# A change to a kernel

A Trainium2 kernel in raw Bass for eight cores. Each change is traced through the code before it is run; then its result is given, and at the end why.

## The inputs

From the reference program:

~~~python
kernel_name = 'mk_adj_resnorm_d2_adj_r2_43e054'
_drawn_inputs = setup_inputs
def setup_inputs(seed: int=0):
    np.random.seed(seed)
    _w = jnp.asarray
    def _rec_inputs():
        import jax
        import jax.numpy as jnp
        _gk = jax.random.key(seed)
        x = -9.806e-05 + 1 * jax.random.normal(jax.random.fold_in(_gk, 1), (4096, 64), jnp.float32)
        _w = (1.0 + jnp.arange(4096, dtype=jnp.float32)) ** (-0.5)
        _w = _w / _w.mean()
        _pij = jnp.clip(0.00195312 * _w[:, None] * _w[None, :], 0.0, 1.0)
        _a = jax.random.uniform(jax.random.fold_in(_gk, 2), (4096, 4096)) < _pij
        adj = _a.astype(jnp.int32)
        return (x, adj)
    x, adj = _rec_inputs()
    def _L0_gnn_setup():
        import jax, jax.numpy as jnp
        import numpy as np
        ALPHA = 0.2
        NEG_BIG = -9000000000000000.0
        key = jax.random.key(seed)
        k1, k2, k3, k4, k5 = jax.random.split(key, 5)
        N, M, F_in, F_out = (4096, 4096, 64, 64)
        item_embs = jax.random.normal(k1, (N, F_in), dtype=jnp.float32)
        entity_embs = jax.random.normal(k2, (M, F_in), dtype=jnp.float32)
        adj = jax.random.randint(k3, (N, M), 0, 2, dtype=jnp.int32)
        W = jax.random.normal(k4, (F_in, F_out), dtype=jnp.float32)
        a = jax.random.normal(k5, (2 * F_out, 1), dtype=jnp.float32)
        return {'item_embs': item_embs, 'entity_embs': entity_embs, 'adj': adj, 'W': W, 'a': a}
    _L0_gnn_all = _L0_gnn_setup()
    _L0_gnn_in = {k: v for k, v in _L0_gnn_all.items() if k in ('entity_embs', 'W', 'a')}
    del _L0_gnn_all
    def _L1_gnn_setup():
        import jax, jax.numpy as jnp
        import numpy as np
        N = 4096
        F_IN = 64
        F_OUT = 64
        ALPHA = 0.2
        NEG_INF = -9000000000000000.0
        key = jax.random.key(seed)
        k1, k2, k3, k4 = jax.random.split(key, 4)
        h = jax.random.normal(k1, (N, F_IN), dtype=jnp.float32)
        adj = jax.random.randint(k2, (N, N), 0, 2, dtype=jnp.int32)
        W = jax.random.normal(k3, (F_OUT, F_IN), dtype=jnp.float32) * (1.0 / np.sqrt(F_IN))
        a = jax.random.normal(k4, (2 * F_OUT,), dtype=jnp.float32) * (1.0 / np.sqrt(2 * F_OUT))
        return {'h': h, 'adj': adj, 'W': W, 'a': a}
    _L1_gnn_all = _L1_gnn_setup()
    _L1_gnn_in = {k: v for k, v in _L1_gnn_all.items() if k in ('W', 'a')}
    del _L1_gnn_all
    return {'x': x, 'adj': adj, 'L0_gnn_entity_embs': _L0_gnn_in['entity_embs'], 'L0_gnn_W': _L0_gnn_in['W'], 'L0_gnn_a': _L0_gnn_in['a'], 'L1_gnn_W': _L1_gnn_in['W'], 'L1_gnn_a': _L1_gnn_in['a']}
def setup_inputs(seed=0):
    import zlib
    import numpy as np
    out = dict(_drawn_inputs(seed))
    spreads = {}
    factors = {}
    for name, (base, spread) in spreads.items():
        noise = np.random.default_rng([zlib.crc32(name.encode()), seed]).standard_normal(out[name].shape)
        drawn = base * np.exp(spread * noise) if base else spread * noise
        out[name] = jnp.asarray(drawn.astype(out[name].dtype))
    for name, factor in factors.items():
        out[name] = (out[name] * factor).astype(out[name].dtype)
    return out
~~~

## The kernel

This version passes the check below. Parts that the changes do not touch are left out, as marked.

~~~python
from contextlib import ExitStack
import concourse.bass as bass
from concourse import mybir
ALU = mybir.AluOpType
ACT = mybir.ActivationFunctionType
AX = mybir.AxisListType
F32 = mybir.dt.float32
BF16 = mybir.dt.bfloat16
I32 = mybir.dt.int32
P = 128
CORES = 8
QUADS = 4
QUAD = P // QUADS
SLOPE = 0.2
EPS = 1e-5
LN2 = 0.6931471805599453
HEIGHT = 1300.0
LARGE = 3e38
BIG = 2.0 ** 60
UNIT = 1.0 / BIG
MASKED = 112.0
WINDOWS = 8
WINDOW = 160.0
TOP = 80.0
OWN_GROUP = 5
CHUNKS = 4
def two_attention_layers(nc, adj, entities, nodes, nodes_T, weights_of_layers, out):
    _, T, F = nodes.shape
    N = T * P
    B = out.shape[0]
    GT = B // P
    G = N // B
    CT = T // CHUNKS
    HALF = P // 2
    OWN = slice(OWN_GROUP * GT, (OWN_GROUP + 1) * GT)
    QUERIES, KEYS = 0, 1
    SLOTS = 3
    BANKS = 5
    PROBS = 20
    STEPS = (G + 1) * T
    FIRST, LAST = G, G + 1
    SPLIT = (OWN_GROUP + 1) * GT
    TILES = (range(T), range(SPLIT), range(SPLIT, T))
    TURN_AT, KEEP_ATTENDED_AT, KEEP_DEN_AT, TURN_DEN_AT = 4, 8, 8, 8
    LATE = (0, 1, G - 1)
    DEN_AT = 17
    GUARD_SUMS_AT, KEEP_SUMS_AT, TURN_GUARD_AT = 16, 20, 20
    GUARD_AT = (17, 24)
    S_AT, KEEP_S_AT = (16, 24), (20, 28)
    U_AT, KEEP_U_AT = (24, 28), (27, 31)
    SUM_AT = 4
    OWN_ROWS_AT, OWN_AT = 15, 16
    EXP_NEG_AT = 25
    WEIGHTS_AT = 15
    OTHERS_AT = (5, 7, 9, 11, 13, 15, 17, 19, 21)
    ATTENDED_ROWS_AT, ROWS_AT = T - 1, (5, 10)
    LAST_ACC_AT, LAST_DEN_AT = 2, 4
    LAST_ROWS_AT, LAST_AT = (3, 7), 9
    LAST_EXP_NEG_AT, LAST_SQUARES_AT, LAST_WEIGHTS_AT = 8, 10, 14
    LAST_SUMS_AT, LAST_KEEP_SUMS_AT, LAST_TURN_AT, LAST_GUARD_AT = 16, 20, 20, 21
    with ExitStack() as ctx:
        def sb(name, shape, dt):
            return ctx.enter_context(nc.sbuf_tensor(name, shape, dt))
        def bank(name, shape):
            return ctx.enter_context(nc.psum_tensor(name, shape, F32))
        def sem(name):
            return ctx.enter_context(nc.semaphore(name))
        edges = sb("edges", [P, SLOTS, T, B], BF16)
        values = [sb("values0", [P, T, F], F32), sb("values1", [P, T, F], F32)]
        x = sb("x", [P, T, F], F32)
        halves = sb("halves", [P, T // 2, F], F32)
        probs = sb("probs", [P, PROBS, B], F32)
        s_row = sb("s_row", [P, 2, B], F32)
        u_rows = sb("u_rows", [P, 2, B], BF16)
        u_wide = sb("u_wide", [P, GT, P], BF16)
        u_whole = sb("u_whole", [P, GT], F32)
        acc_sb = sb("acc_sb", [P, GT, P], F32)
        sums_sb = sb("sums_sb", [P, GT, P], F32)
        attended = sb("attended", [P, 2, GT, P], F32)
        tmp_a = sb("tmp_a", [P, GT, F], F32)
        tmp_b = sb("tmp_b", [P, GT, F], F32)
        nodes_T_sb = sb("nodes_T_sb", [P, B], F32)
        query_weights = sb("query_weights", [P, P], F32)
        diag = sb("diag", [P, B], F32)
        ident = sb("ident", [P, P], F32)
        ident_b = sb("ident_b", [P, P], BF16)
        ones_b = sb("ones_b", [P, P], BF16)
        shift = sb("shift", [P, 2], F32)
        ones = sb("ones", [P, P], F32)
        half = sb("half", [P, 1], F32)
        half_neg = sb("half_neg", [P, GT], F32)
        window_at = sb("window_at", [P, WINDOWS], F32)
        window_log = sb("window_log", [P, 3, WINDOWS], F32)
        w_sb = sb("w_sb", [P, 3 * F + 4], F32)
        w0T_sb, w1_sb = (w_sb[0:F, i * F:(i + 1) * F] for i in range(2))
        w1T_sb = w_sb[:, 2 * F:3 * F]
        a_sb = w_sb[0:F, 3 * F:].rearrange("f (l c) -> f l c", l=2)
        a_rep = sb("a_rep", [F, 2, 2, P], F32)
        w_all = sb("w_all", [P, 2, 2, F], F32)
        w_squares = sb("w_squares", [P, F], F32)
        value_sum = sb("value_sum", [P, 2, F], F32)
        sum_T = sb("sum_T", [F, P], F32)
        d_col = sb("d_col", [P, 2, T], F32)
        nd8_col = sb("nd8_col", [P, 2, T], F32)
        s_col = sb("s_col", [P, T + GT], F32)
        s8_col = sb("s8_col", [P, GT], F32)
        s_over = sb("s_over", [P, T + GT], F32)
        s_rest = sb("s_rest", [P, T + GT], F32)
        ends = sb("ends", [P, 2], F32)
        end_max = sb("end_max", [2, 1], F32)
        end_diag = sb("end_diag", [2, 2], F32)
        span = sb("span", [P, 2, 7], F32)
        z_col = sb("z_col", [P, 2, T], F32)
        z_all = sb("z_all", [P, T, WINDOWS], F32)
        z_new = sb("z_new", [P, GT, WINDOWS], F32)
        guard_weights = sb("guard_weights", [P, 2, T, WINDOWS], BF16)
        den_ones = sb("den_ones", [P, WINDOWS + 1], F32)
        key_sum = sb("key_sum", [P, F], F32)
        found = sb("found", [P, GT, WINDOWS], F32)
        logs = sb("logs", [P, GT, WINDOWS], F32)
        heights = sb("heights", [P, 4, GT], F32)
        u_col = sb("u_col", [P, 2, GT], F32)
        raw_dens = sb("raw_dens", [P, 2, GT], F32)
        last_empty = sb("last_empty", [P, 2, GT], F32)
        last_dens = sb("last_dens", [P, 4, GT], F32)
        last_stats = sb("last_stats", [P, 6, GT], F32)
        pairs_ident = sb("pairs_ident", [P, F], F32)
        den_rows = sb("den_rows", [P, 1], F32)
        key_weight = sb("key_weight", [P, 1], F32)
        parts = sb("parts", [P, 4, GT], F32)
        dens = sb("dens", [P, 3, GT], F32)
        stats = sb("stats", [P, 4, GT], F32)
        score = [bank(f"score{i}", [P, B]) for i in range(BANKS)]
        acc = [bank(f"acc{i}", [P, B]) for i in range(2)]
        sums = bank("sums", [P, B])
        weights_in = sem("weights_in")
        values_in = sem("values_in")
        first_nodes_in = sem("first_nodes_in")
        nodes_in = sem("nodes_in")
        chunk_in = [[sem(f"chunk_in{s}_{c}") for c in range(CHUNKS)] for s in range(SLOTS)]
        nodes_T_in = [sem(f"nodes_T_in{i}") for i in range(2)]
        query_weights_done = sem("query_weights_done")
        query_weights_kept = sem("query_weights_kept")
        rows_spread = sem("rows_spread")
        rows_kept = sem("rows_kept")
        diag_made = sem("diag_made")
        shift0_made = sem("shift0_made")
        u_wide_made = sem("u_wide_made")
        consts_made = sem("consts_made")
        ones_made = sem("ones_made")
        reps_made = sem("reps_made")
        w_done = sem("w_done")
        w_kept = sem("w_kept")
        span1_made = sem("span1_made")
        cols0_made = sem("cols0_made")
        d1_made = sem("d1_made")
        ends_made = sem("ends_made")
        ends_turned = sem("ends_turned")
        end_diag_made = sem("end_diag_made")
        ends_spread = sem("ends_spread")
        ends_kept = sem("ends_kept")
        z0_made = sem("z0_made")
        z1_made = sem("z1_made")
        weights_made = sem("weights_made")
        values_added = sem("values_added")
        sum_T_done = sem("sum_T_done")
        sum_T_kept = sem("sum_T_kept")
        sum_done = sem("sum_done")
        sum_kept = sem("sum_kept")
        primed = sem("primed")
        guard_done = sem("guard_done")
        sums_kept = sem("sums_kept")
        sums_turned = sem("sums_turned")
        guard_read = sem("guard_read")
        scored = sem("scored")
        filled = sem("filled")
        exped = sem("exped")
        used = sem("used")
        counted = sem("counted")
        acc_kept = sem("acc_kept")
        turn_done = sem("turn_done")
        attended_made = sem("attended_made")
        rows_ready = sem("rows_ready")
        rows_summed = sem("rows_summed")
        key_sum_made = sem("key_sum_made")
        den_read = sem("den_read")
        empty_made = sem("empty_made")
        last_empty_made = sem("last_empty_made")
        turners_made = sem("turners_made")
        mean_made = sem("mean_made")
        squared = sem("squared")
        parts_made = sem("parts_made")
        parts_exped = sem("parts_exped")
        den_made = sem("den_made")
        neg_made = sem("neg_made")
        neg_exped = sem("neg_exped")
        spread_var_made = sem("spread_var_made")
        scale_made = sem("scale_made")
        rest_made = sem("rest_made")
        normed = sem("normed")
        stored = sem("stored")
        pool_step = sem("pool_step")
        dve_step = sem("dve_step")
        block = ctx.enter_context(nc.Block())
        def layer_of(n):
            return n // G
        def guard_of(k):
            n, jt = divmod(k, T)
            return n if n < G or jt < SPLIT else LAST
        def first_step(m):
            return m * T if m < LAST else G * T + SPLIT if m == LAST else STEPS
        def part_of(m):
            return max(0, m - G + 1)
        def queries_at(n):
            return slice(n * GT, (n + 1) * GT)
        def edge_slot(n):
            return (n if n < G else OWN_GROUP) % SLOTS
        def edges_come(n):
            return 16 * ((n if n < G else OWN_GROUP) // SLOTS + 1)
        def s_use(n):
            return 2 * n
        def u_use(m):
            return 2 * m + 1 if m < LAST else 2 * G + 2
        def u_cells():
            return u_wide[:, :, :].rearrange("p t (r c) -> p t r c", c=QUAD)
        def window_columns(per_tile, count):
            return per_tile.unsqueeze(2).to_broadcast([P, count, WINDOWS])
        def per_window(row, count):
            return row.unsqueeze(1).to_broadcast([P, count, WINDOWS])
        def wide(column):
            return column.unsqueeze(2).to_broadcast([P, GT, F])
        def over(row, count):
            return row.unsqueeze(1).to_broadcast([P, count, F])
        def guard_bank(m):
            return acc[m % 2] if m - 1 in LATE or m == LAST else sums
        def row_bank(m):
            return acc[1] if m == 0 else acc[m % 2]
        def guard_copy(m):
            return m if m < 2 else 3 if m == 2 else m + 1 if m < FIRST else 10 if m == FIRST else 12
        def den_copy(m):
            return 2 if m == 0 else m + 3 if m < G - 1 else (11, 13, 14)[m - G + 1]
        def sums_out(c):
            return score[0] if c == 14 else acc[(0, 1, 0, 0, 1, 0, 1, 0, 1, 0, 0, 1, 1, 0)[c]]
        def rows_of(g):
            return 3 * g + (g > OWN_GROUP)
        def due(pair, n):
            return pair[n in LATE]
        def turned(m):
            return acc[m % 2][:, B // 2:].rearrange("p (t f) -> p t f", t=GT)
        def turned_den(m):
            return acc[m % 2][:, P:P + GT] if m < LAST else score[0][:, 0:GT]
        def last_room(m):
            rows = attended[:, m % 2, :, :]
            return rows[:, :, 0:F], rows[:, :, F:]
        def by_tile(rows):
            return rows.rearrange("q (t p) -> q t p", t=GT)
        @block.sync
        def _(sp):
            def load_nodes_T(g):
                h = g % 2 * HALF
                sp.dma_start(nodes_T_sb[h:h + HALF, :], nodes_T[g]).then_inc(nodes_T_in[g % 2], 16)
            sp.dma_start(w_sb[:, :], weights_of_layers).then_inc(weights_in, 16)
            sp.dma_start(values[0][:, :, :], entities).then_inc(values_in, 16)
            load_nodes_T(0)
            sp.dma_start(x[:, 0:GT, :], nodes[:, 0:GT, :]).then_inc(first_nodes_in, 16)
            load_nodes_T(1)
            sp.wait_ge(chunk_in[0][CHUNKS - 2], 16)
            sp.dma_start(x[:, GT:T, :], nodes[:, GT:T, :]).then_inc(nodes_in, 16)
            for g in range(2, G):
                sp.wait_ge(rows_spread, s_use(g - 2) + 1)
                load_nodes_T(g)
            sp.wait_ge(normed, G + 1)
            sp.dma_start(out.rearrange("(p t) f -> p t f", t=GT),
                         values[0][:, OWN, :]).then_inc(stored, 16)
            sp.wait_ge(stored, 16)
        @block.gpsimd
        def _(pool):
            steps = [0]
            def mine(ins):
                steps[0] += 1
                ins.then_inc(pool_step, 1)
                pool.wait_ge(pool_step, steps[0])
            def load(g):
                if g >= SLOTS:
                    pool.wait_ge(guard_done, g - SLOTS + 1)
                    pool.wait_ge(scored, T * (g - SLOTS + 1))
                for c in range(CHUNKS):
                    pool.dma_start(edges[:, g % SLOTS, c * CT:(c + 1) * CT, :], adj[g, c]
                                   ).then_inc(chunk_in[g % SLOTS][c], 16)
            def add_values():
                rows, count = values[0], T // 2
                while count >= 1:
                    ins = pool.tensor_tensor(halves[:, 0:count, :], rows[:, 0:count, :],
                                             rows[:, count:2 * count, :], ALU.add)
                    if count == 1:
                        ins.then_inc(values_added, 1)
                    else:
                        mine(ins)
                    rows, count = halves, count // 2
            def bound_keys():
                hi, lo, width, scale = (span[:, 1, i:i + 1] for i in range(4))
                pool.wait_ge(w_kept, 1)
                row, count = w_all[:, 1, KEYS, :], F
                mine(pool.tensor_tensor(w_squares[:, :], row, row, ALU.mult))
                while count > 1:
                    count //= 2
                    mine(pool.tensor_tensor(w_squares[:, 0:count], w_squares[:, 0:count],
                                            w_squares[:, count:2 * count], ALU.add))
                mine(pool.tensor_scalar(lo, w_squares[:, 0:1], 1.02 * F, None, ALU.mult))
                mine(pool.tensor_tensor(hi, lo, half[:, :], ALU.pow))
                mine(pool.tensor_scalar(shift[:, 1:2], hi, (1 + SLOPE) * UNIT, MASKED * UNIT,
                                        ALU.mult, ALU.add))
                mine(pool.tensor_scalar(lo, hi, -1.0, None, ALU.mult))
                mine(pool.tensor_scalar(width, hi, 2.0 / (WINDOW * WINDOWS), 1.0, ALU.mult, ALU.max))
                mine(pool.tensor_tensor(scale, width, half_neg[:, 0:1], ALU.pow))
                mine(pool.tensor_tensor(scale, scale, scale, ALU.mult))
                per_bit, lift, floor = (span[:, 1, i:i + 1] for i in range(4, 7))
                mine(pool.tensor_scalar(per_bit, width, LN2 * 2.0 ** -23, None, ALU.mult))
                mine(pool.tensor_scalar(window_log[:, 2, :], window_log[:, 0, :], width, None, ALU.mult))
                mine(pool.tensor_scalar(lift, width, HEIGHT, hi, ALU.mult, ALU.subtract))
                pool.tensor_tensor(floor, lo, lift, ALU.add).then_inc(span1_made, 1)
                pool.wait_ge(span1_made, 1)
            def summed(ins, count):
                ins.then_inc(rows_ready, 1)
                pool.wait_ge(rows_ready, count)
                pool.wait_ge(rows_summed, count)
            def attend(g):
                here, to = x[:, queries_at(g), :], values[1][:, queries_at(g), :]
                pool.wait_ge(den_made, g + 1)
                pool.wait_ge(sum_kept, 1)
                mine(pool.tensor_tensor(tmp_a[:, :, :], over(value_sum[:, 0, :], GT),
                                        wide(dens[:, 0, :]), ALU.mult))
                pool.tensor_tensor(tmp_a[:, :, :], tmp_a[:, :, :], here, ALU.add
                                   ).then_inc(pool_step, 1)
                steps[0] += 1
                mine(pool.tensor_tensor(tmp_b[:, :, :], attended[:, g % 2, :, 0:F],
                                        attended[:, g % 2, :, F:], ALU.add))
                mine(pool.tensor_tensor(tmp_b[:, :, :], tmp_b[:, :, :], wide(dens[:, 2, :]), ALU.mult))
                pool.tensor_tensor(tmp_b[:, :, :], tmp_b[:, :, :], tmp_a[:, :, :], ALU.add
                                   ).then_inc(neg_made, 1)
                pool.wait_ge(neg_made, g + 1)
                mine(pool.tensor_scalar(to, tmp_b[:, :, :], LARGE, 0.0, ALU.min, ALU.max))
                mine(pool.tensor_tensor(to, to, here, ALU.add))
                pool.wait_ge(neg_exped, g + 1)
                mine(pool.tensor_scalar(tmp_a[:, :, :], tmp_a[:, :, :], 1.0, 0.0, ALU.min, ALU.max))
                pool.tensor_tensor(to, to, tmp_a[:, :, :], ALU.add).then_inc(rows_ready, 1)
            def normalise(g):
                to, at = values[1][:, queries_at(g), :], rows_of(g)
                pool.wait_ge(rows_ready, at + 1)
                pool.wait_ge(rows_summed, at + 1)
                mine(pool.tensor_scalar(stats[:, 1, :], stats[:, 0, :], 1.0 / F, 0.0, ALU.mult, ALU.add))
                mine(pool.tensor_tensor(to, to, wide(stats[:, 1, :]), ALU.subtract))
                summed(pool.tensor_tensor(tmp_b[:, :, :], to, to, ALU.mult), at + 2)
                mine(pool.tensor_scalar(stats[:, 3, :], stats[:, 2, :], 1.0 / F, EPS, ALU.mult,
                                        ALU.add))
                mine(pool.tensor_tensor(stats[:, 1, :], stats[:, 3, :], half_neg[:, :], ALU.pow))
                pool.tensor_tensor(to, to, wide(stats[:, 1, :]), ALU.mult).then_inc(normed, 1)
                pool.wait_ge(normed, g + 1)
# ... lines 359 to 389 left out
            def add_rest():
                rest = halves[:, 0:GT, :]
                pool.wait_ge(last_empty_made, 1)
                pool.wait_ge(sum_kept, 1)
                mine(pool.tensor_tensor(rest, over(value_sum[:, 0, :], GT), wide(last_empty[:, 0, :]),
                                        ALU.mult))
                pool.tensor_tensor(rest, rest, x[:, queries_at(G - 1), :], ALU.add
                                   ).then_inc(rest_made, 1)
            def normalise_last():
                to = values[1][:, queries_at(G - 1), :]
                pool.wait_ge(z1_made, G)
                pool.wait_ge(squared, 1)
                mine(pool.tensor_tensor(to, to, wide(last_stats[:, 1, :]), ALU.add))
                pool.tensor_tensor(to, to, wide(last_stats[:, 4, :]), ALU.mult).then_inc(normed, 1)
                pool.wait_ge(normed, G)
            def take_power(count):
                pool.wait_ge(spread_var_made, count)
                pool.tensor_tensor(last_stats[:, 4, :], last_stats[:, 3, :], half_neg[:, :], ALU.pow
                                   ).then_inc(scale_made, 1)
# ... lines 409 to 441 left out
        def _(act):
            def make_weights0():
                act.wait_ge(z0_made, 1)
                nc.scalar.activation(guard_weights[:, 0, :, :], z_all[:, :, :], ACT.Exp
                                     ).then_inc(weights_made, 1)
            def make_weights1(g):
                act.wait_ge(z1_made, g + 1)
                nc.scalar.activation(guard_weights[:, 1, queries_at(g), :], z_new[:, :, :],
                                     ACT.Exp).then_inc(weights_made, 1)
            def exp_step(k):
                act.wait_ge(filled, k + 1)
                if k >= PROBS:
                    act.wait_ge(counted, (k - PROBS) // QUADS + 1)
                n, jt = divmod(k, T)
                nc.scalar.activation(probs[:, k % PROBS, :], score[k % BANKS][:, :], ACT.Exp,
                                     bias=d_col[:, layer_of(n), jt:jt + 1], scale=BIG
                                     ).then_inc(exped, 1)
            def keep_s(n):
                act.wait_ge(rows_spread, s_use(n) + 1)
                if n >= 2:
                    act.wait_ge(scored, first_step(n - 1))
                if n == 0:
                    act.wait_ge(shift0_made, 1)
                if n == G:
                    nc.scalar.copy(s_row[:, n % 2, :], row_bank(n)[:, :]).then_inc(rows_kept, 1)
                else:
                    nc.scalar.activation(s_row[:, n % 2, :], row_bank(n)[:, :], ACT.Identity,
                                         bias=shift[:, 0:1]).then_inc(rows_kept, 1)
            def keep_u(m):
                act.wait_ge(rows_spread, u_use(m) + 1)
                if m >= 2:
                    act.wait_ge(filled, first_step(m - 1))
                nc.scalar.copy(u_rows[:, m % 2, :], row_bank(m)[:, :]).then_inc(rows_kept, 1)
            def keep_acc(m):
                act.wait_ge(used, m + 1)
                if m >= 1:
                    act.wait_ge(turn_done, m)
                nc.scalar.copy(acc_sb[:, :, :], by_tile(acc[m % 2][:, :])).then_inc(acc_kept, 1)
            def keep_attended(m):
                act.wait_ge(turn_done, m + 1)
                if m >= 2:
                    act.wait_ge(normed, m - 1)
                nc.scalar.copy(attended[:, m % 2, :, :], by_tile(acc[m % 2][:, :])
                               ).then_inc(attended_made, 1)
            def keep_sums(guard=None, den=None):
                rows, at = sums, 0
                if guard is not None:
                    act.wait_ge(guard_done, guard + 1)
                    rows, at = guard_bank(guard), guard_copy(guard)
                if den is not None:
                    act.wait_ge(counted, first_step(den + 1) // QUADS)
                    at = den_copy(den)
                if at > 0:
                    act.wait_ge(sums_turned, at)
                nc.scalar.copy(sums_sb[:, :, :], by_tile(rows[:, :])).then_inc(sums_kept, 1)
            def exp_neg(n):
                act.wait_ge(neg_made, n + 1)
                nc.scalar.activation(tmp_a[:, :, :], tmp_b[:, :, :], ACT.Exp).then_inc(neg_exped, 1)
            def exp_last(m):
                act.wait_ge(neg_made, min(m, G) + 1)
                room, exps = last_room(m)
                nc.scalar.activation(exps, room, ACT.Exp).then_inc(neg_exped, 1)
            def square_last(n, rows):
                act.wait_ge(mean_made, n - G + 2)
                _, room = last_room(n if n < G else LAST)
                for t in range(GT):
                    last = nc.scalar.activation(room[:, t, :], rows[:, t, :], ACT.Square, scale=0.125,
                                                bias=last_stats[:, 2, t:t + 1],
                                                accum_out=last_stats[:, 5, t:t + 1])
                last.then_inc(squared, 1)
            def exp_parts():
                act.wait_ge(parts_made, 1)
                nc.scalar.activation(parts[:, 2:4, :], parts[:, 2:4, :], ACT.Exp
                                     ).then_inc(parts_exped, 1)
            def keep_sum_T():
                act.wait_ge(sum_T_done, 1)
                nc.scalar.copy(sum_T[:, :], acc[FIRST % 2][0:F, 0:P]).then_inc(sum_T_kept, 1)
            def keep_sum():
                act.wait_ge(sum_done, 1)
                nc.scalar.copy(value_sum[:, 0, :], acc[1][:, P:P + F]).then_inc(sum_kept, 1)
            keep_s(0)
            make_weights0()
            keep_sums(guard=0)
            keep_u(0)
            for k in range(STEPS):
                n, jt = divmod(k, T)
                if n > 0 and jt == (TURN_AT if n < G else LAST_ACC_AT):
                    keep_acc(n - 1)
                if n == G and jt == LAST_DEN_AT:
                    keep_sums(den=G - 1)
                if 0 < n < G and jt == KEEP_ATTENDED_AT:
                    keep_attended(n - 1)
                if 0 < n < G and jt == KEEP_DEN_AT:
                    keep_sums(guard=None if n in LATE else n + 1, den=n - 1)
                if n in LATE and jt == KEEP_SUMS_AT:
                    keep_sums(guard=n + 1)
                if n == 0 and jt == SUM_AT + QUADS:
                    keep_sum()
                if n >= 2 and jt == (WEIGHTS_AT if n < G else LAST_WEIGHTS_AT - 1):
                    make_weights1(n - 2)
                if 0 < n < G and jt == EXP_NEG_AT:
                    exp_neg(n - 1)
                if n == G:
                    if jt == LAST_EXP_NEG_AT:
                        exp_last(G - 1)
                    if jt == LAST_SQUARES_AT:
                        square_last(G - 1, values[1][:, queries_at(G - 1), :])
                    if jt == LAST_WEIGHTS_AT:
                        make_weights1(G - 1)
                    if jt == LAST_KEEP_SUMS_AT:
                        keep_sums(guard=LAST)
                    if jt == SPLIT:
                        keep_u(LAST)
                    if jt == SPLIT + 2:
                        keep_acc(FIRST)
                    if jt == SPLIT + 4:
                        keep_sums(den=FIRST)
                    if jt == SPLIT + 7:
                        keep_sum_T()
                if n < G and jt == due(KEEP_S_AT, n):
                    keep_s(n + 1)
                if n < G and jt == due(KEEP_U_AT, n):
                    keep_u(n + 1)
                exp_step(k)
            exp_parts()
            keep_sums(den=LAST)
            keep_acc(LAST)
            exp_last(LAST)
            square_last(G, values[0][:, OWN, :])
        @block.vector
        def _(dve):
            steps = [0]
            def step(ins):
                ins.then_inc(dve_step, 1)
                steps[0] += 1
                return steps[0]
            def mine(ins):
                dve.wait_ge(dve_step, step(ins))
            products = probs[:, 0:T * F // B, :].rearrange("p k b -> p (k b)").rearrange(
                "p (t f) -> p t f", f=F)
            few_products = attended[:, :, :, :].rearrange("p m t (h f) -> p (m t h) f", f=F)
            def project(rows, which, to, room):
                mine(dve.tensor_tensor(room, rows, over(w_all[:, 0, which, :], rows.shape[1]),
                                       ALU.mult))
                return dve.tensor_reduce(to, room, AX.X, ALU.add)
            def other_queries():
                room = few_products.shape[1] // 2
                dve.wait_ge(nodes_in, 16)
                for first in range(GT, T, room):
                    tiles = slice(first, min(first + room, T))
                    at = step(dve.tensor_tensor(few_products[:, 0:tiles.stop - first, :], x[:, tiles, :],
                                                over(w_all[:, 0, QUERIES, :], tiles.stop - first),
                                                ALU.mult))
                    yield
                    dve.wait_ge(dve_step, at)
                    at = step(dve.tensor_reduce(s_col[:, tiles],
                                                few_products[:, 0:tiles.stop - first, :],
                                                AX.X, ALU.add))
                    yield
                    dve.wait_ge(dve_step, at)
                offsets(0, slice(GT, T))
                yield
            def offsets(layer, tiles):
                s = s_col[:, tiles]
                step(dve.tensor_scalar(s_over[:, tiles], s, span[:, layer, 5:6], None, ALU.subtract))
                step(dve.tensor_scalar(s_rest[:, tiles], s, SLOPE * UNIT, shift[:, layer:layer + 1],
                                       ALU.mult, ALU.subtract))
            def key_range():
                d, z = d_col[:, 0, :], z_col[:, 0, :]
                hi, lo, width, scale = (span[:, 0, i:i + 1] for i in range(4))
                dve.tensor_reduce(ends[:, 0:1], d, AX.X, ALU.max).then_inc(ends_made, 1)
                mine(dve.tensor_reduce(ends[:, 1:2], d, AX.X, ALU.min))
                dve.tensor_scalar(ends[:, 1:2], ends[:, 1:2], -1.0, None, ALU.mult
                                  ).then_inc(ends_made, 1)
                dve.wait_ge(ends_turned, 1)
                mine(dve.tensor_reduce(end_max[:, :], sums[0:2, 0:P], AX.X, ALU.max))
                dve.tensor_scalar(end_diag[:, :], ident[0:2, 0:2], end_max[:, :], None, ALU.mult
                                  ).then_inc(end_diag_made, 1)
                dve.wait_ge(ends_spread, 1)
                dve.tensor_copy(hi, sums[:, 0:1]).then_inc(ends_kept, 1)
                dve.tensor_scalar(lo, sums[:, 1:2], -1.0, None, ALU.mult).then_inc(ends_kept, 1)
                dve.wait_ge(ends_kept, 2)
                mine(dve.scalar_tensor_tensor(out=shift[:, 0:1], in0=lo, scalar=-SLOPE, in1=hi,
                                              op0=ALU.mult, op1=ALU.add))
                dve.tensor_scalar(shift[:, 0:1], shift[:, 0:1], MASKED, UNIT, ALU.add, ALU.mult
                                  ).then_inc(shift0_made, 1)
                mine(dve.tensor_tensor(width, hi, lo, ALU.subtract))
                mine(dve.tensor_scalar(width, width, 1.0 / (WINDOW * WINDOWS), 1.0,
                                       ALU.mult, ALU.max))
                mine(dve.reciprocal(scale, width))
                mine(dve.tensor_scalar(z, d, hi, scale, ALU.subtract, ALU.mult))
                mine(dve.tensor_tensor(z_all[:, :, :], window_columns(z, T),
                                       per_window(window_at[:, :], T), ALU.add))
                dve.tensor_scalar(z_all[:, :, :], z_all[:, :, :], TOP, None, ALU.min
                                  ).then_inc(z0_made, 1)
                dve.wait_ge(shift0_made, 1)
                dve.tensor_scalar(nd8_col[:, 0, :], d, -(1 - SLOPE) * UNIT, shift[:, 0:1],
                                  ALU.mult, ALU.add).then_inc(cols0_made, 1)
                per_bit, lift, floor = (span[:, 0, i:i + 1] for i in range(4, 7))
                step(dve.tensor_scalar(per_bit, width, LN2 * 2.0 ** -23, None, ALU.mult))
                step(dve.tensor_scalar(window_log[:, 1, :], window_log[:, 0, :], width, None, ALU.mult))
                mine(dve.tensor_scalar(lift, width, HEIGHT, hi, ALU.mult, ALU.subtract))
                mine(dve.tensor_tensor(floor, lo, lift, ALU.add))
            def guard(m):
                layer, tiles = m // G, queries_at(min(m, G))
                per_bit, floor = span[:, layer, 4:5], span[:, layer, 6:7]
                z, t, top = (heights[:, i, :] for i in range(3))
                dve.wait_ge(sums_turned, guard_copy(m) + 1)
                dve.tensor_reduce(found[:, :, :],
                                  by_tile(sums_out(guard_copy(m))[:, :]).rearrange(
                                      "p t (q c) -> p t c q", q=QUADS)[:, :, 0:WINDOWS, :],
                                  AX.X, ALU.add).then_inc(guard_read, 1)
                yield
                dve.wait_ge(guard_read, m + 1)
                at = step(dve.scalar_tensor_tensor(out=logs[:, :, :], in0=found[:, :, :].bitcast(I32),
                                                   scalar=per_bit,
                                                   in1=per_window(window_log[:, 1 + layer, :], GT),
                                                   op0=ALU.mult, op1=ALU.add))
                yield
                dve.wait_ge(dve_step, at)
                at = step(dve.scalar_tensor_tensor(out=logs[:, :, :], in0=found[:, :, :], scalar=0.0,
                                                   in1=logs[:, :, :], op0=ALU.is_gt, op1=ALU.mult))
                yield
                dve.wait_ge(dve_step, at)
                at = step(dve.tensor_reduce(z, logs[:, :, :], AX.X, ALU.max))
                yield
                dve.wait_ge(dve_step, at)
                if m == G - 1:
                    step(dve.tensor_scalar(last_empty[:, 1, :], z, 1.0, float(N), ALU.is_le, ALU.mult))
                    dve.tensor_scalar(last_empty[:, 0, :], z, 1.0, 1.0 / N, ALU.is_le, ALU.mult
                                      ).then_inc(last_empty_made, 1)
                if m >= G:
                    dve.tensor_scalar(parts[:, m - G, :], z, 1.0, BIG, ALU.is_le, ALU.mult
                                      ).then_inc(empty_made, 1)
                at = step(dve.scalar_tensor_tensor(out=t, in0=z, scalar=floor, in1=s_over[:, tiles],
                                                   op0=ALU.max, op1=ALU.add))
                yield
                dve.wait_ge(dve_step, at)
                at = step(dve.scalar_tensor_tensor(out=top, in0=t, scalar=SLOPE, in1=t,
                                                   op0=ALU.mult, op1=ALU.max))
                yield
                dve.wait_ge(dve_step, at)
                if m >= 1:
                    dve.wait_ge(rows_spread, u_use(m - 1) + 1)
                step(dve.scalar_tensor_tensor(out=u_whole[:, :], in0=top, scalar=-UNIT,
                                              in1=s_rest[:, tiles], op0=ALU.mult, op1=ALU.add))
                at = step(dve.scalar_tensor_tensor(
                    out=u_cells()[:, :, :, 0], in0=top.unsqueeze(2).to_broadcast([P, GT, QUADS]),
                    scalar=-UNIT, in1=s_rest[:, tiles].unsqueeze(2).to_broadcast([P, GT, QUADS]),
                    op0=ALU.mult, op1=ALU.add))
                yield
                dve.wait_ge(dve_step, at)
# ... lines 694 to 700 left out
            def score_step(k):
# ... lines 702 to 708 left out
                if jt % CT == 0:
                    dve.wait_ge(chunk_in[edge_slot(n)][jt // CT], edges_come(n))
                if k >= BANKS:
                    dve.wait_ge(exped, k - BANKS + 1)
# ... lines 713 to 716 left out
            def read_den(m):
                at = den_copy(m)
                dve.wait_ge(sums_turned, at + 1)
                dve.tensor_reduce(raw_dens[:, m % 2, :],
                                  by_tile(sums_out(at)[:, :]).rearrange(
                                      "p t (q c) -> p t q c", q=QUADS)[:, :, :, WINDOWS],
                                  AX.X, ALU.add).then_inc(den_read, 1)
            def safe_den(n, raw):
                if n > 0:
# ... lines 726 to 736 left out
            def denominators(n):
                read_den(n)
                yield
                dve.wait_ge(den_read, n + 1)
                yield from safe_den(n, raw_dens[:, n % 2, :])
            def last_denominator():
                dve.wait_ge(last_empty_made, 1)
                dve.wait_ge(sums_turned, den_copy(G - 1) + 1)
                dve.tensor_tensor(last_dens[:, 0, :], turned_den(G - 1), last_empty[:, 1, :], ALU.add
                                  ).then_inc(den_read, 1)
                yield
                dve.wait_ge(den_read, G)
                at = step(dve.reciprocal(last_dens[:, 1, :], last_dens[:, 0, :]))
                yield
                dve.wait_ge(dve_step, at)
            def weigh_values(m, by, rest):
                room, _ = last_room(m)
                dve.wait_ge(turn_done, m + 1)
                for t in range(GT):
                    last = dve.scalar_tensor_tensor(out=room[:, t, :], in0=turned(m)[:, t, :],
                                                    scalar=by[:, t:t + 1], in1=rest[:, t, :],
                                                    op0=ALU.mult, op1=ALU.add)
                last.then_inc(neg_made, 1)
            def add_elu(n, m, here, to):
                room, exps = last_room(m)
                mean, scaled = last_stats[:, 1, :], last_stats[:, 2, :]
                dve.wait_ge(neg_made, n + 1)
                at = step(dve.scalar_tensor_tensor(out=to, in0=room, scalar=0.0, in1=here,
                                                   op0=ALU.max, op1=ALU.add))
                yield
# ... lines 767 to 771 left out
                dve.wait_ge(dve_step, at)
                at = step(dve.tensor_reduce(last_stats[:, 0, :], to, AX.X, ALU.add))
                yield
                dve.wait_ge(dve_step, at)
# ... lines 776 to 779 left out
            def spread_var(n):
                dve.wait_ge(squared, n - G + 2)
                dve.tensor_scalar(last_stats[:, 3, :], last_stats[:, 5, :], EPS, None, ALU.add
                                  ).then_inc(spread_var_made, 1)
            def make_keys():
# ... lines 785 to 790 left out
                dve.wait_ge(dve_step, at)
                at = step(dve.tensor_reduce(dots, tmp_b[:, :, :], AX.X, ALU.add))
                yield
                spread_var(G - 1)
# ... lines 795 to 818 left out
            def last_results():
                yield from last_denominator()
                dve.wait_ge(rest_made, 1)
                weigh_values(G - 1, last_dens[:, 1, :], halves[:, 0:GT, :])
                yield
                yield from add_elu(G - 1, G - 1, x[:, queries_at(G - 1), :],
                                   values[1][:, queries_at(G - 1), :])
                yield from make_keys()
# ... lines 827 to 871 left out
            def finish():
                to = values[0][:, OWN, :]
                for _ in add_elu(G, LAST, values[1][:, OWN, :], to):
                    pass
                spread_var(G)
                dve.wait_ge(mean_made, 2)
                dve.wait_ge(scale_made, 2)
                for t in range(GT):
                    last = dve.tensor_scalar(to[:, t, :], to[:, t, :], last_stats[:, 1, t:t + 1],
                                             last_stats[:, 4, t:t + 1], ALU.add, ALU.mult)
                last.then_inc(normed, 1)
            def sum_rows(g, which):
                dve.wait_ge(rows_ready, rows_of(g) + which + 1)
                rows = values[1][:, queries_at(g), :] if which == 0 else tmp_b[:, :, :]
                to = (stats[:, 0, :], stats[:, 2, :], d_col[:, 1, queries_at(g)],
                      s_col[:, queries_at(G)])[which]
                dve.tensor_reduce(to, rows, AX.X, ALU.add).then_inc(rows_summed, 1)
            def own_queries_row():
                dve.wait_ge(rows_summed, rows_of(OWN_GROUP) + 4)
                offsets(1, queries_at(G))
                at = step(dve.tensor_scalar(s8_col[:, :], s_col[:, queries_at(G)], (1 - SLOPE) * UNIT,
                                            shift[:, 1:2], ALU.mult, ALU.add))
                yield
                dve.wait_ge(dve_step, at)
                dve.tensor_tensor(by_tile(diag[:, :]), ident[:, :].unsqueeze(1).to_broadcast([P, GT, P]),
                                  s8_col[:, :].unsqueeze(2).to_broadcast([P, GT, P]),
                                  ALU.mult).then_inc(diag_made, 1)
            def make_turners():
                dve.wait_ge(consts_made, 1)
                dve.wait_ge(w_kept, 1)
                step(dve.tensor_tensor(pairs_ident[:, :], ident[:, 0:F], ident[:, F:], ALU.add))
                step(dve.tensor_reduce(key_weight[:, :], w_all[:, 1, KEYS, :], AX.X, ALU.add))
                dve.tensor_reduce(den_rows[:, :],
                                  ident[:, :].rearrange("p (q c) -> p c q", q=QUADS)[:, WINDOWS, :],
                                  AX.X, ALU.add).then_inc(turners_made, 1)
            dve.memset(ones[:, :], 1.0).then_inc(ones_made, 1)
            dve.memset(ones_b[:, :], 1.0).then_inc(ones_made, 1)
# ... lines 909 to 931 left out
            dve.wait_ge(first_nodes_in, 16)
            mine(project(x[:, 0:GT, :], QUERIES, s_col[:, 0:GT], products[:, 0:GT, :]))
            offsets(0, slice(0, GT))
            make_turners()
            dve.wait_ge(primed, 1)
# ... lines 937 to 941 left out
            for k in range(STEPS):
# ... lines 943 to 945 left out
                if k == 0:
                    others = other_queries()
                if k in OTHERS_AT:
                    next(others, None)
                if jt == 0:
# ... lines 951 to 986 left out
        def _(pe):
            def guard_sums(m):
# ... lines 989 to 993 left out
                if m == LAST:
                    pe.wait_ge(neg_made, G)
                tiles = TILES[part]
                for jt in tiles:
                    if part == 0 and jt == 0:
                        pe.wait_ge(weights_made, 1)
                    if part > 0 and jt % GT == 0:
                        pe.wait_ge(weights_made, 2 + jt // GT)
                    if jt % CT == 0:
                        pe.wait_ge(chunk_in[edge_slot(n)][jt // CT], edges_come(n))
                    q = jt % QUADS
                    last = pe.matmul(guard_bank(m)[q * QUAD:q * QUAD + WINDOWS, :],
                                     guard_weights[:, min(part, 1), jt, :],
                                     edges[:, edge_slot(n), jt, :],
                                     start=jt < tiles[0] + QUADS, stop=jt > tiles[-1] - QUADS)
                last.then_inc(guard_done, 1)
            def turn_sums(c):
                pe.wait_ge(sums_kept, c + 1)
                for m in range(G - 1):
                    if c == den_copy(m):
                        pe.wait_ge(attended_made, m + 1)
                for m in (2, FIRST, LAST):
                    if c == guard_copy(m):
                        pe.wait_ge(den_read, m - 1)
                for t in range(GT):
                    last = pe.transpose(by_tile(sums_out(c)[:, :])[:, t, :], sums_sb[:, t, :], ident[:, :])
                last.then_inc(sums_turned, 1)
            def fill(k):
                m, r = guard_of(k), k % QUADS * QUAD
                if k == first_step(m):
                    pe.wait_ge(rows_kept, u_use(m) + 1)
                pe.wait_ge(scored, k + 1)
                pe.matmul(score[k % BANKS][:, :], ones_b[r:r + QUAD, :], u_rows[r:r + QUAD, m % 2, :],
                          start=False, stop=True, skip_group_check=True).then_inc(filled, 1)
# ... lines 1028 to 1043 left out
            def count(b):
                m = guard_of(b * QUADS)
                if b * QUADS == first_step(m):
                    pe.wait_ge(sums_kept, den_copy(m - 1) + 1 if m > 0 else 1)
                for q in range(QUADS):
                    last = pe.matmul(sums[q * QUAD:q * QUAD + WINDOWS + 1, :], den_ones[:, :],
                                     probs[:, (b * QUADS + q) % PROBS, :],
                                     start=b * QUADS == first_step(m),
                                     stop=(b + 1) * QUADS == first_step(m + 1))
                last.then_inc(counted, 1)
            def use_quad(k):
                for i in range(QUADS if k >= 0 else 0):
                    use(k + i)
            def count_quad(k):
                if k >= 0:
                    count(k // QUADS)
# ... lines 1060 to 1072 left out
            def turn_den(m):
                pe.wait_ge(sums_kept, den_copy(m) + 1)
                for t in range(GT):
                    last = pe.matmul(turned_den(m)[:, t:t + 1], sums_sb[:, t, :], den_rows[:, :],
                                     start=True, stop=True)
                last.then_inc(sums_turned, 1)
            def sum_over_partitions():
                pe.wait_ge(values_added, 1)
                pe.matmul(acc[1][:, P:P + F], ones[:, :], halves[:, 0, :], start=True, stop=True
                          ).then_inc(sum_done, 1)
            def spread_s(n):
                h = n % 2 * HALF
                pe.wait_ge(nodes_T_in[n % 2], 16 * (n // 2 + 1))
                if n > 0:
                    pe.wait_ge(guard_read, n + 1)
                pe.matmul(row_bank(n)[:, :], query_weights[h:h + HALF, :], nodes_T_sb[h:h + HALF, :],
                          start=True, stop=True).then_inc(rows_spread, 1)
            def spread_own_s():
                pe.wait_ge(diag_made, 1)
                pe.wait_ge(guard_read, FIRST + 1)
                pe.matmul(row_bank(G)[:, :], ones[:, :], diag[:, :], start=True, stop=True
                          ).then_inc(rows_spread, 1)
            def spread_u(m):
                pe.wait_ge(u_wide_made, m + 1)
                pe.wait_ge(rows_kept, u_use(m))
                for t in range(GT):
                    last = pe.matmul(by_tile(row_bank(m)[:, :])[:, t, :], u_wide[:, t, :], ident_b[:, :],
                                     start=True, stop=True)
                last.then_inc(rows_spread, 1)
            def sum_results():
                pe.wait_ge(key_sum_made, 1)
                pe.wait_ge(acc_kept, FIRST + 1)
                pe.matmul(acc[FIRST % 2][0:F, 0:P], key_sum[:, :], ones[:, :], start=True, stop=True
                          ).then_inc(sum_T_done, 1)
            def weigh_sum():
                pe.wait_ge(sum_T_kept, 1)
                pe.matmul(acc[FIRST % 2][:, P + F:2 * P], sum_T[:, :], w1T_sb[0:F, :], start=True,
                          stop=True).then_inc(sum_done, 1)
            def fills(k, tiles):
                for i in tiles:
                    fill(k + i)
            def beside(n, jt):
# ... lines 1115 to 1208 left out
def order(core):
    return [(core - OWN_GROUP + i) % CORES for i in range(CORES)]
def kernel(x, adj, L0_gnn_entity_embs, L0_gnn_W, L0_gnn_a, L1_gnn_W, L1_gnn_a):
# ... lines 1212 to 1217 left out
    N, F = x.shape
    B, T = N // CORES, N // P
# ... lines 1220 to 1222 left out
    GT = B // P
    blocks = adj.reshape(CORES, P, GT, CORES, P, GT)
    def by_partition(rows, seq):
        return rows.reshape(CORES, P, GT, F)[seq].transpose(1, 0, 2, 3).reshape(P, T, F)
    def given(core):
        seq = order(core)
        mine = blocks[seq][:, :, :, seq].transpose(0, 3, 4, 5, 2, 1)
        mine = mine.reshape(CORES, CHUNKS, CORES // CHUNKS, P, GT, B).transpose(0, 1, 3, 2, 4, 5)
        return {
            "adj": mine.reshape(CORES, CHUNKS, P, T // CHUNKS, B),
            "entities": by_partition(e, seq),
            "nodes": by_partition(x, seq),
            "nodes_T": x.reshape(CORES, P, GT, F)[seq].transpose(0, 3, 2, 1).reshape(CORES, F, B),
            "weights_of_layers": weights,
        }
# ... lines 1238 to 1240 left out
    args = {k[3:-5]: nc.dram_tensor(k, a.shape, _mybir.dt.from_np(a.dtype), kind="ExternalInput").ap()
            for k, a in arrays[0].items()}
    out = nc.dram_tensor("out_dram", (B, F), _mybir.dt.from_np(x.dtype), kind="ExternalOutput").ap()
# ... lines 1244 to 1247 left out
~~~

## The check

Each version is built for the chip and then run in the instruction-level simulator with its race detector on. The run must end, and the outputs must be finite and agree with the reference within bounds. A version can fail by a data race, a semaphore race, a deadlock, NaN or inf, wrong values, a read of memory that it has not written, or a refusal by the build. The simulator fills memory that was never written with NaN and refuses most reads of bytes that still belong to an earlier tile.

## Change 1, to the kernel above

~~~diff
--- before.py
+++ after.py
@@ -52,7 +52,7 @@
     OWN_ROWS_AT, OWN_AT = 15, 16
     EXP_NEG_AT = 25
     WEIGHTS_AT = 15
-    OTHERS_AT = (5, 7, 9, 11, 13, 15, 17, 19, 21)
+    OTHERS_AT = (9, 12, 15, T + 2, T + 4, T + 6, T + 8, T + 10, T + 12, T + 14, T + 15, T + 16)
     ATTENDED_ROWS_AT, ROWS_AT = T - 1, (5, 10)
     LAST_ACC_AT, LAST_DEN_AT = 2, 4
     LAST_ROWS_AT, LAST_AT = (3, 7), 9
@@ -263,9 +263,11 @@
             sp.dma_start(values[0][:, :, :], entities).then_inc(values_in, 16)
             load_nodes_T(0)
             sp.dma_start(x[:, 0:GT, :], nodes[:, 0:GT, :]).then_inc(first_nodes_in, 16)
+            sp.wait_ge(chunk_in[0][CHUNKS - 1], 16)
+            sp.dma_start(x[:, GT:3 * GT, :], nodes[:, GT:3 * GT, :]).then_inc(nodes_in, 16)
             load_nodes_T(1)
-            sp.wait_ge(chunk_in[0][CHUNKS - 2], 16)
-            sp.dma_start(x[:, GT:T, :], nodes[:, GT:T, :]).then_inc(nodes_in, 16)
+            sp.wait_ge(chunk_in[1][CHUNKS - 1], 16)
+            sp.dma_start(x[:, 3 * GT:T, :], nodes[:, 3 * GT:T, :]).then_inc(nodes_in, 16)
             for g in range(2, G):
                 sp.wait_ge(rows_spread, s_use(g - 2) + 1)
                 load_nodes_T(g)
@@ -588,19 +590,20 @@
                 room = few_products.shape[1] // 2
                 dve.wait_ge(nodes_in, 16)
                 for first in range(GT, T, room):
+                    if first == GT + room:
+                        dve.wait_ge(nodes_in, 32)
                     tiles = slice(first, min(first + room, T))
-                    at = step(dve.tensor_tensor(few_products[:, 0:tiles.stop - first, :], x[:, tiles, :],
+                    here = few_products[:, 0:tiles.stop - first, :]
+                    at = step(dve.tensor_tensor(here, x[:, tiles, :],
                                                 over(w_all[:, 0, QUERIES, :], tiles.stop - first),
                                                 ALU.mult))
                     yield
                     dve.wait_ge(dve_step, at)
-                    at = step(dve.tensor_reduce(s_col[:, tiles],
-                                                few_products[:, 0:tiles.stop - first, :],
-                                                AX.X, ALU.add))
+                    at = step(dve.tensor_reduce(s_col[:, tiles], here, AX.X, ALU.add))
                     yield
                     dve.wait_ge(dve_step, at)
-                offsets(0, slice(GT, T))
-                yield
+                    offsets(0, tiles)
+                    yield
             def offsets(layer, tiles):
                 s = s_col[:, tiles]
                 step(dve.tensor_scalar(s_over[:, tiles], s, span[:, layer, 5:6], None, ALU.subtract))
~~~

### Trace

1. The diff, hunk by hunk.
 - `OTHERS_AT` goes from nine steps (5..21) to twelve: 9, 12, 15, then T+2 to T+16. It drives `next(others, None)` on the vector engine.
 - The sync queue now issues `x[:, GT:3 * GT, :]` after `chunk_in[0][CHUNKS - 1]`, then `load_nodes_T(1)`, then `x[:, 3 * GT:T, :]` after `chunk_in[1][CHUNKS - 1]`. Both `x` transfers increment `nodes_in` by 16.
 - `other_queries` keeps its wait for 16, adds a wait for 32 at the second trip, names `here`, and moves `offsets(0, tiles)` and a `yield` into the loop. It touches `few_products` (a view of `attended`), `x`, `s_col`, `s_over` and `s_rest`.

2. Shapes. N = 4096 and P = 128 give T = 32; B = 512 gives GT = 4 and G = 8; CT = 8. `attended` is `[P, 2, GT, P]`, so `few_products` has 2*4*2 = 16 rows of 64 floats, and `room = few_products.shape[1] // 2` = 8. `range(GT, T, room)` gives 4, 12, 20, 28: tiles 4:12, 12:20, 20:28, 28:32. There are four trips of three yields, twelve in all. The new tuple has 3 + 9 = 12 entries, so the generator's work is finished at step 48.

3. Do the new loads cover the reads? The first trip reads tiles 4:12, exactly GT:3*GT. The second has first = 12 = GT + room and waits for 32 before reading 12:20. The ranges close on `if first == GT + room:`.

4. Can the new sync waits deadlock? `load(g)` waits only for `g >= SLOTS`, so if groups 0 and 1 are loaded in sequence, neither `chunk_in` wait depends on compute. `load_nodes_T(1)` is delayed behind group 0's last chunk, which is also needed by the guard sums and which depends on nothing from node block 1. The pool's call order is left out, but the printed `load` adds no dependency on `nodes_in`. No cycle appears.

5. Are the offsets ready when used? `guard(1)` reads `queries_at(1)` = 4:8, and in a late iteration starts at step 24; the third `next`, at step 15, issues `offsets(0, 4:12)`. `guard(2)` starts at 32 + 24 = 56 and reads 8:12, also from the first trip. Trip four's offsets are issued at step 48, before `guard(3)`. The late timing is enough for these consumers.

6. Can `dve.wait_ge(nodes_in, 16)` be met by the wrong bytes? Two increments go to `nodes_in`: the transfer of tiles 4:12 and that of tiles 12:32. Between their issues the sync queue executes only `load_nodes_T(1)` and `sp.wait_ge(chunk_in[1][CHUNKS - 1], 16)`. That wait follows an edge transfer issued by gpsimd; it says nothing about completion of the first `x` transfer. No `sp.wait_ge(nodes_in, 16)` is present, nor any wait on the vector engine's consumption.

7. The two transfers may therefore be in flight together. The Trainium skill's page on DMA bandwidth and descriptors says that a transfer's increment arrives as separate +1 writes from the engines, that completion is not FIFO per issuing engine, and that with two transfers sharing a semaphore a wait for the first count can pass on increments of the second. Concretely, ten counts from the first transfer and six from the second make 16 while part of `x[:, 4:12, :]` is still absent. The first multiplication at step 9 would read it. The old code had one increment on `nodes_in`, so 16 could mean only that transfer. The later wait for 32 is sound by itself, but it does not repair the earlier wait. This is a semaphore race.

8. Do other shared DMA semaphores have this form? `nodes_T_in[g % 2]` is reused, but `sp.wait_ge(rows_spread, s_use(g - 2) + 1)` proves that the earlier load was consumed. `chunk_in` slots are reused behind `guard_done` and `scored`. Those pairs are separated by a consumer; the new pair is not.

9. What else uses `few_products` after step 32? Its rows 0:8 are `attended[:, 0, :, :]`, because m is the outermost factor of `(m t h)`. On ScalarE, `keep_attended(0)` runs at n = 1, `KEEP_ATTENDED_AT` = 8, step 40, and writes `attended[:, 0, :, :]`. The old generator finished at step 21, before that. Now the calls from step 34 are: 34 multiply, 36 reduce, 38 offsets, 40 multiply, 42 reduce, 44 offsets, 46 multiply, 47 reduce, 48 offsets.

10. Is the step 40 multiplication ordered with `keep_attended(0)`? ScalarE waits for `turn_done` 1 and, through earlier `exp_step`s, for fills up to step 39; those follow scores up to step 39. That orders the reduction called at 36, whose completion is awaited at 38, but not the later multiplication at 40. On the other side, score 39 requires only `exped` >= 39 - 5 + 1 = 35, which precedes the copy before `exp_step(40)`. No printed line orders the copy with the multiplication at 40 or its reduction at 42. Parts of `score_step` and `turn` are left out; the printed bank wait does not order them. This is a data race on `attended`.

11. Is there also a definite overwrite? Before the call at step 46, score 45 waits for `exped` >= 41, which is `exp_step(40)` and so follows `keep_attended(0)`. The multiplication at 46 writes rows 0:4, that is `attended[:, 0, 0:2, :]`. Pool's `attend(0)` first waits for `den_made` 1; denominators start at `DEN_AT` = 17, step 49. Its read `attended[:, g % 2, :, 0:F]` would then find products in place of the attention result. Values would be wrong even after a favourable race.

12. Operand legality: `here` is the same fp32 SBUF view as before, and `offsets` uses the same operand forms on 8 or 4 columns. There is no new allocation.

13. Weighing. Two structural faults stand: the ambiguous count on `nodes_in`, used at step 9, and the late reuse of `attended`, first conflicting at step 40. Both belong to the schedule as written; the semaphore fault comes first in execution. A checker that treated the two transfers of one queue as ordered would instead report the data race at step 40. The forecast is a semaphore race, with the `attended` race as the nearest alternative; passing would require both to escape and the overwritten values to be harmless.

Verdict before the run: it fails with a semaphore race (chance of passing: 3 in 100).

### Result

The version failed with a semaphore race.

~~~text
SemaphoreRace: DVE (I-1731) waits for semaphore $103 nodes_in >= 16, which can be met by SP (I-57) (incremented it to 16) and also by SP (I-60) (incremented it to 32): on hardware the wait may pass after either.
~~~

## Trying a fix

Step 7 holds: SP I-57 carries the first `x` load (to 16), I-60 the second (to 32), and DVE I-1731 waits for 16. SP must wait for 16 between them. Steps 10 and 11 also need product space outside `attended[:, 0, :, :]`; `values[1]` stays free until each `attend(g)`.

~~~diff
--- before.py
+++ after.py
@@ -268,4 +268,5 @@
             load_nodes_T(1)
             sp.wait_ge(chunk_in[1][CHUNKS - 1], 16)
+            sp.wait_ge(nodes_in, 16)
             sp.dma_start(x[:, 3 * GT:T, :], nodes[:, 3 * GT:T, :]).then_inc(nodes_in, 16)
             for g in range(2, G):
@@ -594,5 +595,5 @@
                         dve.wait_ge(nodes_in, 32)
                     tiles = slice(first, min(first + room, T))
-                    here = few_products[:, 0:tiles.stop - first, :]
+                    here = values[1][:, tiles, :]
                     at = step(dve.tensor_tensor(here, x[:, tiles, :],
                                                 over(w_all[:, 0, QUERIES, :], tiles.stop - first),
~~~

The increments of I-60 now follow the 16 counts that the vector engine waits for. Products go to tiles 4 to 31 of `values[1]`; `attend(0)` writes only tiles 0 to 3, and each later `attend(g)` waits for a `den_made` that follows the last reduction. `attended` is left alone, and no space is added. The remaining risk is a left-out early use of `values[1]` or an ordering that relied on the old timing. Chance of passing: 88 in 100.

The patched version passed the check.

The pass confirms the two mends together, not each alone; the patched version was not run on a chip. The new wait cures the count, and the move of `here` takes the products out of `attended`. That `values[1]` "stays free" until `attend(g)` leaned on left-out lines. In the printed code tiles 28 to 31 are written later by `add_elu` in `last_results`, on the vector engine that also runs the reductions. The second `x` load can no longer overlap the first. Raising `dve.wait_ge(nodes_in, 16)` to 32 would instead hold tiles 4:12 for both loads.

## Why change 1 failed

The deciding rule comes from the tools' source: an increment that a wait did not count is safe if it is ordered after the wait or after the increments that the wait counted. The second load's increments were ordered after neither. Before the change one load counted on `nodes_in`. On a chip, the Trainium skill's DMA page has engines post separately, so tiles 4:12 could be read stale. The second rule, for the fault that the run did not reach, is that scratch writes must be ordered with the buffer's other accesses and must not land between another writer's result and its read; `OTHERS_AT` used to end at step 21, before `keep_attended(0)`.

The trace in hindsight. The forecast was right. Steps 6 and 7 decided it, and both hold. The split of ten and six counts in step 7 is a possible chip case, not run.

The result settles the doubt of step 13 about a checker that orders the transfers of one queue. The `attended` fault of steps 9 to 11 was not shown by any run: the first run ended at the semaphore race, and the patched version puts those products in `values[1]`. Step 4's pool call order and step 10's ordering leaned partly on left-out lines.

To carry over. When one DMA load is split into two, check whether an intermediate wait on their shared semaphore can be met by the second transfer's increments; it is safe if those are ordered after the wait or after the counts that it needs. When scratch work is moved later, check also who has taken over its buffer by then.
